# A change to a kernel

A Trainium2 kernel in raw Bass. Each change is traced through the code before it is run; then its result is given, and at the end why.

## The inputs

From the reference program:

~~~python
kernel_name = 'mk_seq_preln_d1_jaxref_r8_15c86d'
~~~

The reference program's inputs, by name, type and shape:

~~~text
L0_attn_x: float32 [32, 256, 128]
L0_attn_W_hg: float32 [384, 128]
L0_attn_b_hg: float32 [384]
L0_attn_W_out: float32 [128, 192]
L0_attn_b_out: float32 [128]
L0_attn_h0: float32 [192]
L0_ffn_ln1_g: float32 [128]
L0_ffn_ln1_b: float32 [128]
L0_ffn_ln2_g: float32 [128]
L0_ffn_ln2_b: float32 [128]
L0_ffn_Wq: float32 [128, 128]
L0_ffn_Wk: float32 [128, 128]
L0_ffn_Wv: float32 [128, 128]
L0_ffn_Wo: float32 [128, 128]
L0_ffn_Wg: float32 [128, 8]
L0_ffn_W1: float32 [8, 128, 512]
L0_ffn_b1: float32 [8, 512]
L0_ffn_W2: float32 [8, 512, 128]
L0_ffn_b2: float32 [8, 128]
~~~

## The kernel

This version passes the check below. Parts that the changes do not touch are left out, as marked.

~~~python
from contextlib import ExitStack
import numpy as np
import concourse.bass as bass
from concourse import mybir
ALU = mybir.AluOpType
ACT = mybir.ActivationFunctionType
AX = mybir.AxisListType
F32 = mybir.dt.float32
F16 = mybir.dt.float16
I32 = mybir.dt.int32
U32 = mybir.dt.uint32
P = 128
D = 128
NB, SL = 32, 256
T = NB * SL
NT = T // P
NG = NT // 4
NO = NT // 8
DI = 192
HC = DI // 2
HK = 64
NCH = DI // HK
H, DH = 16, 8
# ... lines 24 to 30 stand in the diff
BLK0 = [0]
for q0, q1 in zip(SEQ0, SEQ0[1:]):
    BLK0.append(BLK0[-1] + 2 * (q1 - q0) * SL // BS + NE - 1)
NBLK = BLK0[-1]
HN, HBLK = TILE0[1], BLK0[1]
EPS = 1e-5
MUL = 32.0
BIG = 3.0e38
C_ID = 0
C_TRI = C_ID + P
C_KEY = C_TRI + P
C_END = C_KEY + NE
def constants():
    c = np.zeros((P, C_END), np.float32)
    c[:, C_ID:C_ID + P] = np.eye(P)
    c[:, C_TRI:C_TRI + P] = np.triu(np.ones((P, P)), 1)
    c[:, C_KEY:C_KEY + NE] = NE - np.arange(NE)
    blocks = np.arange(NBLK, dtype=np.float32)[None]
    edge = np.zeros((4, 4, 2, SL), np.float16)
    edge[:, :, 1, :] = MUL
    return c, edge.reshape(4, -1), blocks
def layer_kernel(nc, x, w_hg, b_hg, w_out, b_out, h0, g1, be1, g2, be2, wq, wk, wv, wo, wg, w1, b1,
# ... lines 53 to 55 left out
    xs = nc.dram_tensor("expert_in", (NBLK * BS, 2 * D), F16, kind="Internal").ap()
    ys = nc.dram_tensor("expert_out", (NBLK * BS, D), F32, kind="Internal").ap()
    hl_dram = nc.dram_tensor("qk_parts", (NB, P, 4, SL), F16, kind="Internal").ap()
    ctx = ExitStack()
    with ctx:
        def sb(name, shape, dt=F32):
            return ctx.enter_context(nc.sbuf_tensor(name, shape, dt))
        def sem(name):
            return ctx.enter_context(nc.semaphore(name))
        bank = [ctx.enter_context(nc.psum_tensor(f"bank{k}", [P, 512], F32)) for k in range(8)]
# ... lines 66 to 68 left out
        ones = sb("ones", [P, P])
        X = sb("X", [P, NT, D])
        HT = sb("HT", [P, T])
# ... lines 72 to 74 left out
        MHL = HT[:, :].bitcast(F16).rearrange("p (n d) -> p n d", d=2 * D)
# ... lines 76 to 99 left out
        VA = [sb(f"VA{s}", [P, 16, 64]) for s in range(2)]
        arena = sb("arena", [P, 8640])
        at = [0]
        def view(n, dt=F32):
            words = n if dt == F32 else n // 2
            v = arena[:, at[0]:at[0] + words]
            at[0] += words
            assert at[0] <= 8640
            return v if dt == F32 else v.bitcast(dt)
# ... lines 109 to 113 left out
        w3h, w3l = (view(3 * D, F16).rearrange("p (a d) -> p a d", a=3) for _ in range(2))
# ... lines 115 to 121 left out
        bo_hi = zflat[:, 7040:7040 + D // 2].bitcast(F16)
        ot = [view(NCH * 512).rearrange("p (c t) -> p c t", c=NCH) for _ in range(2)]
        zero = view(512)
        at[0] = 0
        hl = [view(2 * 4 * SL, F16).rearrange("p (b c t) -> p b c t", b=2, c=4) for _ in range(2)]
        htg = [view(2 * 512, F16).rearrange("p (c t) -> p c t", c=2) for _ in range(2)]
        at[0] = 0
        PT = [view(512) for _ in range(8)]
        CT = view(512).rearrange("p (a t) -> p a t", a=2)
        nmax = [view(2 * H).rearrange("p (t h) -> p t h", t=2) for _ in range(2)]
        nmt = [view(SL, F16)[0:H, :] for _ in range(2)]
        rden = view(2 * H).rearrange("p (t h) -> p t h", t=2)
        CN = view(2 * D).rearrange("p (t d) -> p t d", t=2)
        CNT = view(SL)
        at[0] = 0
# ... lines 137 to 143 stand in the diff
        tot, off, nblk, endb = (view(NE) for _ in range(4))
        cnts = view(2 * NE)
        blkc = view(HBLK * NE)[0:1, :].rearrange("p (b e) -> p b e", e=NE)
        blkf = sb("blkf", [1, HBLK])
        blke = sb("blke", [1, NBLK], I32)
        cntn = sb("cntn", [P, NE], I32)
        idx = sb("idx", [P, 2, NT], U32)
        wts = sb("wts", [P, 2, NT])
        at[0] = 0
        XT = [view(2 * BS, F16).rearrange("p (c t) -> p c t", c=2) for _ in range(4)]
        G32 = [view(FC * BS) for _ in range(2)]
        GH, GL = ([QK[s][:, 2 * k:2 * k + 2, :, :].rearrange("p a b t -> p (a b t)") for s in range(4)]
                  for k in range(2))
        YB = [view(2 * D).rearrange("p (h d) -> p h d", h=2) for _ in range(2)]
        at[0] = 0
        gat = [Z, MH]
        ob = [view(4 * D).rearrange("p (n d) -> p n d", n=4) for _ in range(2)]
        cmb = view(4 * D).rearrange("p (n d) -> p n d", n=4)
# ... lines 162 to 168 left out
        x_in = [sem(f"x_in{k}") for k in range(NO)]
# ... lines 170 to 172 left out
        rows_clear = sem("rows_clear")
# ... lines 174 to 231 left out
        x3_ready = sem("x3_ready")
# ... lines 233 to 242 left out
        lg_read = sem("lg_read")
        cnt_read = sem("cnt_read")
# ... lines 245 to 248 left out
        mh_ready = sem("mh_ready")
# ... lines 250 to 252 left out
        cnt_sum = sem("cnt_sum")
        dif_ready = sem("dif_ready")
        exp6 = sem("exp6")
# ... lines 256 to 262 stand in the diff
        b1_done = sem("b1_done")
        b1_added = sem("b1_added")
        w1_own = sem("w1_own")
        id_ready = sem("id_ready")
        up_done = sem("up_done")
        gelu_done = sem("gelu_done")
        gl_ready = sem("gl_ready")
# ... lines 270 to 276 stand in the diff
        gh_own = sem("gh_own")
# ... lines 278 to 284 stand in the diff
        def group_at(b):
            j, g = divmod(b, 4)
            return 2 * j + g if b >= 0 and g < 2 and j < LAST else None
# ... lines 288 to 291 left out
            return buf[:, 4 * i:4 * i + 4, :]
        def octet(buf, j):
            return buf[:, 8 * j:8 * j + 8, :]
# ... lines 295 to 307 stand in the diff
            for b in range(4 * end, NBLK):
                body(b, b % 4)
        def exists(b):
            return not isinstance(b, int) or 0 <= b < NBLK
        block = ctx.enter_context(nc.Block())
        @block.sync
        def _(sp):
            def load_x(j):
                sp.dma_start(octet(X, j), x_tok[:, 8 * j:8 * j + 8, :]).then_inc(x_in[j], 16)
            def par(dst, src):
                sp.dma_start(dst, src, allow_slow_non_contiguous=True).then_inc(params_in, 16)
            def per_channel(h, col, src):
                for c, lo, hi, u, at_ in ((0, 0, 64, 0, 0), (1, 64, 96, 0, 0), (1, 0, 32, 1, 32), (2, 32, 96, 1, 0)):
                    par(col[64 * h + at_:64 * h + at_ + hi - lo, :, c:c + 1], src[lo:hi, u::2])
            def more(dst, src):
                sp.dma_start(dst, src).then_inc(more_in, 16)
            load_x(0)
            sp.dma_start(cst[:, :], const).then_inc(const_in, 16)
            load_x(1)
            sp.dma_start(whg_in, w_hg).then_inc(hg_in, 16)
            load_x(2)
            load_x(3)
            for k, src in enumerate((wq, wk, wv)):
                sp.dma_start(w3_in[:, k, :], src).then_inc(qkv_in, 16)
            load_x(4)
            load_x(5)
            sp.wait_ge(preset, 2)
            for r in range(4):
                sp.dma_start(bo32[32 * r:32 * r + 1, :], b_out).then_inc(bout_in, 16)
# ... lines 337 to 342 left out
            for k, src in enumerate((g1, be1, g2, be2)):
                par(aff[:, k:k + 1], src)
# ... lines 345 to 347 left out
            more(b1s[:, :], b1)
            more(b2b[:, :, :], b2.rearrange("(a e) d -> a e d", a=1).broadcast_to([P, NE, D]))
            sp.wait_ge(x_in[NO - 1], 16)
            sp.wait_ge(zero_ready, 1)
            rows = NBLK * BS // P
            xz = xs.rearrange("(p r) d -> p (r d)", r=rows)
            for k in range(rows * D // 512):
                sp.dma_start(xz[:, 1024 * k:1024 * k + 1024], zero.bitcast(F16)).then_inc(rows_clear, 16)
            sp.wait_ge(qk_zero, 4)
            for s in range(4):
                sp.dma_start(QK[s][31::32, :, :, :].rearrange("j g c t -> j (g c t)"), const_sel).then_inc(edge_in, 16)
            def load_qk(n):
                k = n // 2
                sp.wait_ge(hl_out[k % 2], 16 * (k // 2 + 1))
                if n >= 4:
                    sp.wait_ge(st_done, 16 * (n - 4) + 16)
                else:
                    sp.wait_ge(edge_in, 64)
                for r, (q, k) in enumerate(((0, 2), (1, 2), (0, 3))):
                    sp.dma_start(QK[n % 4][r::4, :, :, :], hl_dram[n, :, q:k + 1:k - q, :]
                                 .rearrange("(m g) c t -> m g c t", g=4)).then_inc(qk_in[n % 4], 16)
            for i in range(NG):
                sp.wait_ge(hi_ready, i + 1)
                sp.wait_ge(lo_ready, i + 1)
                sp.dma_start(hl_dram[2 * i:2 * i + 2].rearrange("b p c t -> p b (c t)"),
# ... lines 373 to 375 left out
            def load_max(n):
                sp.wait_ge(nmt_ready, n + 1)
                sp.dma_start(QK[n % 4][31::32, :, 0, :], nmt[n % 2])\
                  .then_inc(nmt_in[n % 4], 16)
            def load_weight(k):
                if k >= 2:
                    sp.wait_ge(wsplit, 2 * (k - 1))
                e = k % NE
                if k < NE:
                    sp.dma_start(wst[k % 2][:, :], w1[e]).then_inc(wst_in[k % 2], 16)
# ... lines 386 to 389 left out
            for n in range(1, NB):
                if n + 2 < NB:
# ... lines 392 to 397 left out
            def store_block(b, s):
                sp.wait_ge(yb_ready, b + 1)
                sp.dma_start(ys[bass.ds(b * BS, BS), :].rearrange("(h p) d -> p h d", p=P), YB[s])\
                  .then_inc(yb_out[s], 16)
            def load_block(b, q):
                sp.dma_start_transpose(XT[q], xs[bass.ds(b * BS, BS), :]).then_inc(xt_in[q], 16)
            def blocks_io(b, q):
                if exists(b + 7):
                    sp.wait_ge(up_done, b + 4)
                    load_block(b + 7, (q + 3) % 4)
                store_block(b, q % 2)
            sp.wait_ge(lg_done, 2 * NO)
            sp.wait_ge(scattered[0], 32 * HN)
            for b in range(7):
# ... lines 412 to 418 stand in the diff
            for s in range(2):
                sp.wait_ge(o_out[s], 16 * NG // 2)
        @block.gpsimd
        def _(pool):
# ... lines 423 to 427 left out
            def scaled(dst, src, j, n, t):
                return nc.gpsimd.tensor_scalar(dst, src, rr[j % 2][:, n, t:t + 1], nmr[j % 2][:, n, t:t + 1],
                                               ALU.mult, ALU.add)
# ... lines 431 to 435 left out
            def normed1(j):
# ... lines 437 to 439 left out
                for t in range(4, 8):
                    last = scaled(xh[j % 2][:, t, :], X[:, 8 * j + t, :], j, 0, t)
                last.then_inc(xh1p, 1)
            nc.gpsimd.memset(bo32, 0.0).then_inc(preset, 1)
            nc.gpsimd.memset(zero, 0.0).then_inc(zero_ready, 1)
# ... lines 445 to 448 left out
            nc.gpsimd.memset(ones[:, :], 1.0).then_inc(ones_ready, 1)
# ... lines 450 to 457 left out
            for j in range(NO):
# ... lines 459 to 464 left out
                if j == 3:
                    pool.wait_ge(whg_ready, 1)
                    nc.gpsimd.tensor_tensor(whg[:, 1, :], whg_in, whg[:, 0, :], ALU.subtract).then_inc(whg_ready, 1)
                if j == 4:
# ... lines 469 to 471 left out
                    for h in range(2):
# ... lines 473 to 475 left out
                        nc.gpsimd.tensor_tensor(bo16[64 * h + 32:64 * h + 33, 0, :], bo32[64 * h + 32:64 * h + 33, :],
                                                bo_hi[64 * h + 32:64 * h + 33, :], ALU.subtract).then_inc(bout_ready, 1)
# ... lines 478 to 494 left out
            nc.gpsimd.tensor_tensor(w3l[:, :, :], w3[:, :, :], w3h[:, :, :], ALU.subtract).then_inc(w3_ready, 1)
# ... lines 496 to 509 left out
            def zed(i):
                j, k = i // 2, 4 * (i % 2) + 3
                scaled(Z[:, 4 * i + 3, :], X[:, 4 * i + 3, :], j, 0, k).then_inc(z_pool, 1)
# ... lines 513 to 516 left out
            pool.wait_ge(scan_done, 2 * NCH * NO)
# ... lines 518 to 525 left out
            def expand(b):
# ... lines 527 to 529 left out
                src = V32[:, 2 * b:2 * b + 2, :].rearrange("p k (h e d) -> p (k h) e d", e=2, d=DH)
                dst = VA[b % 2][:, :, :].rearrange("p a c -> p (a c)")
                for gg in range(2):
                    last = nc.gpsimd.tensor_copy(
                        VA[b % 2][:, :, 48 * gg:48 * gg + DH], src[:, :, gg, :])
                    last.then_inc(va_ready, 1)
            def split_weight(k):
                e, src = k % NE, wst[k % 2][:, :]
                if k < NE:
                    whi, wlo = w1h[:, e, :], w1l[:, e, :]
                else:
                    src = src.rearrange("p (c d) -> p c d", d=D)
                    whi, wlo = w2p[:, e, :, 0, :], w2p[:, e, :, 1, :]
                pool.wait_ge(wst_in[k % 2], 16 * (k // 2 + 1))
                if k < NE:
                    pool.wait_ge(b1_done, k + 1)
                    nc.gpsimd.tensor_scalar(src, src, aff[:, 2:3], 1.0, ALU.mult, ALU.mult).then_inc(w1_own, 1)
                    pool.wait_ge(w1_own, k + 1)
                nc.gpsimd.tensor_copy(whi, src).then_inc(wsplit, 1)
                pool.wait_ge(wsplit, 2 * k + 1)
                nc.gpsimd.tensor_tensor(wlo, src, whi, ALU.subtract).then_inc(wsplit, 1)
            pool.wait_ge(rows_clear, 16 * (NBLK * BS // 512))
            expand(0)
            expand(1)
            def small5(op, *args):
                op(*args).then_inc(ln5_own, 1)
            def moments5(j):
                T_, S_ = nc.gpsimd.tensor_tensor, nc.gpsimd.tensor_scalar
# ... lines 558 to 560 left out
                small5(T_, ssum[:, :], mom[:, :, 1], mom[:, :, 4], ALU.add)
                small5(T_, sdif[:, :], mom[:, :, 1], mom[:, :, 4], ALU.subtract)
                small5(T_, sm2[:, :], mom[:, :, 2], mom[:, :, 5], ALU.add)
                pool.wait_ge(ln5_own, 7 * j + 3)
                small5(S_, mean[0][:, :], ssum[:, :], 0.5, 0.0, ALU.mult, ALU.add)
                small5(T_, sq[:, :], sdif[:, :], sdif[:, :], ALU.mult)
                pool.wait_ge(ln5_own, 7 * j + 5)
                small5(S_, sq[:, :], sq[:, :], D / 4.0, 0.0, ALU.mult, ALU.add)
                pool.wait_ge(ln5_own, 7 * j + 6)
                small5(T_, sq[:, :], sm2[:, :], sq[:, :], ALU.add)
                pool.wait_ge(ln5_own, 7 * j + 7)
                S_(vv[0][:, 0, :], sq[:, :], 1.0 / D, EPS, ALU.mult, ALU.add).then_inc(norm5, 1)
                pool.wait_ge(norm5, j + 1)
                T_(rr[0][:, 0, :], vv[0][:, 0, :], mhalf[:, 0, :], ALU.pow).then_inc(rs5, 1)
            def normed5(j, g):
                pool.wait_ge(rs5, j + 1)
                if j >= 2:
                    pool.wait_ge(tp5, 2 * j - 2)
                    pool.wait_ge(mh_ready, j - 1)
                for t in range(4 * g, 4 * g + 4):
                    last = nc.gpsimd.tensor_scalar(xh[j % 2][:, t, :], Z[:, 8 * j + t, :], mean[0][:, t:t + 1],
                                                   rr[0][:, 0, t:t + 1], ALU.subtract, ALU.mult)
                last.then_inc(xh5, 1)
            def hi5(j):
                pool.wait_ge(va_ready, 2 * (4 * j + 4))
                pool.wait_ge(xh5, 2 * j + 2)
                nc.gpsimd.tensor_copy(octet(MHL, j)[:, :, 0:D], xh[j % 2][:, :, :]).then_inc(hi5_ready, 1)
            def lo5(j):
                pool.wait_ge(hi5_ready, j + 1)
                nc.gpsimd.tensor_tensor(octet(MHL, j)[:, :, D:2 * D], xh[j % 2][:, :, :], octet(MHL, j)[:, :, 0:D],
                                        ALU.subtract).then_inc(mh_ready, 1)
            def base(j):
# ... lines 593 to 599 stand in the diff
            def scatter_due(before):
                i = sent[0]
                if i < 2 * HN and scatter_step(i) < before:
                    if i == 0:
                        pool.wait_ge(mh_ready, OCT0[1])
                        pool.wait_ge(idx_ready, 1)
                    pool.wait_ge(st_done, min(scatter_step(i), 16 * NB - 1) + 1)
# ... lines 607 to 610 left out
            for b in range(2, NB + 1):
                if b < NB:
# ... lines 613 to 615 left out
                j, phase = divmod(b - 6, 4)
# ... lines 617 to 627 left out
                if 0 <= j < OCT0[1] and phase == 2:
                    base(j)
                while scatter_due(due):
                    pass
            for _ in range(5):
                scatter_due(32 * NB)
            pool.wait_ge(norm_last, 1)
            nc.gpsimd.tensor_tensor(rr[1][:, 0, :], vv[1][:, 0, :], mhalf[:, 0, :], ALU.pow).then_inc(rs_last, 1)
            for _ in range(4):
                scatter_due(32 * NB)
# ... lines 638 to 646 stand in the diff
                        pool.wait_ge(down_done, ahead * (HBLK - 10) // (2 * (NT - HN) - 8) + 1)
                    scatter(n, k)
# ... lines 649 to 664 stand in the diff
        @block.scalar
        def _(act):
            def copy(dst, src):
                return nc.scalar.activation(dst, src, ACT.Copy)
            def normed1(j):
# ... lines 670 to 672 left out
                for t in range(4):
                    last = nc.scalar.activation(xh[j % 2][:, t, :], X[:, 8 * j + t, :], ACT.Identity,
# ... lines 675 to 682 left out
            for s in range(2, 4):
                qk = QK[s][:, :, :, :].rearrange("p g c t -> p (g c t)")
                for k in range(4):
                    last = copy(qk[:, 512 * k:512 * k + 512], zero)
# ... lines 687 to 733 left out
            act.wait_ge(scan_done, 2 * NCH * NO)
# ... lines 735 to 766 left out
            def exp_gate(part):
                act.wait_ge(dif_ready, part + 1)
                n = TILE0[part + 1] - TILE0[part]
                nc.scalar.activation(w_2[:, 0:n], dif[:, 0:n], ACT.Exp).then_inc(exp6, 1)
            for s in range(2):
                act.wait_ge(hl_out[s], 16 * NG // 2)
            max_evac(0)
            for b in range(NB + 1):
                for c in range(16):
                    if b < NB:
# ... lines 777 to 784 stand in the diff
                        max_evac(b + 1)
                    if b > 0 and c == 10:
                        cnt_evac(b - 1)
            act.wait_ge(nmr5, 1)
            act.wait_ge(tp5, 2 * LAST - 2)
            act.wait_ge(mh_ready, LAST - 1)
# ... lines 791 to 795 left out
                act.wait_ge(tp5, 2 * LAST + g + 1)
                nc.scalar.activation(MT_last[g], bank[g][:, :], ACT.Identity, bias=aff[:, 3:4], scale=aff[:, 2:3])\
                    .then_inc(mt_ready, 1)
# ... lines 799 to 805 stand in the diff
                e = act.value_load(blke[0:1, bass.ds(b, 1)], min_val=0, max_val=NE - 1)
                act.wait_ge(up_done, b + 1)
                used(act, gl_ready, b - 1)
                for c in range(FC):
                    last = nc.scalar.activation(G32[s][:, BS * c:BS * c + BS],
                                                bank[2 + 2 * s + c // 2][:, BS * (c % 2):BS * (c % 2) + BS],
                                                ACT.Gelu_apprx_tanh, bias=b1s[:, bass.ds(e * FC + c, 1)])
                last.then_inc(gelu_done, 1)
                used(act, down_done, b - 3)
                act.wait_ge(gelu_done, b + 1)
                copy(GH[q][:, 0:2 * BS], G32[s][:, 0:2 * BS]).then_inc(gh_act, 1)
# ... lines 817 to 823 stand in the diff
            count = [0]
            def own(ins):
                ins.then_inc(dve_own, 1)
# ... lines 827 to 834 left out
            def moments(j, done, second=False):
                s = j % 2
                V.tensor_tensor(ssum[:, :], mom[:, :, 1], mom[:, :, 4], ALU.add)
                V.tensor_tensor(sdif[:, :], mom[:, :, 1], mom[:, :, 4], ALU.subtract)
                own(V.tensor_tensor(sm2[:, :], mom[:, :, 2], mom[:, :, 5], ALU.add))
                settled()
                V.tensor_scalar(mean[s][:, :], ssum[:, :], 0.5, None, ALU.mult)
                own(V.scalar_tensor_tensor(sq[:, :], sdif[:, :], D / 4.0, sdif[:, :], ALU.mult, ALU.mult))
                settled()
                own(V.tensor_tensor(sq[:, :], sm2[:, :], sq[:, :], ALU.add))
# ... lines 845 to 847 left out
                V.tensor_scalar(vv[s][:, 0, :], sq[:, :], 1.0 / D, EPS, ALU.mult, ALU.add).then_inc(done, 1)
# ... lines 849 to 868 left out
            for j in range(NO):
# ... lines 870 to 874 left out
                if j == NO - 2:
                    dve.wait_ge(params_in, 16 * NPAR)
                    V.tensor_scalar(bh2[:, 0, :], bhg[:, 0, :], 0.5, None, ALU.add)
                    V.tensor_scalar(bh2[:, 1, :], bhg[:, 1, :], -1.0, None, ALU.mult).then_inc(bias_ready, 1)
# ... lines 879 to 889 left out
            def product(u):
# ... lines 891 to 893 left out
                V.tensor_tensor(zg[s], zg[s], gv[s], ALU.mult).then_inc(v_ready, 1)
            def scans(u):
# ... lines 896 to 899 left out
                for b in range(2):
                    t = slice(SL * b, SL * b + SL)
                    V.tensor_tensor_scan(ot[j % 2][:, c, t], ag[s][:, t], zg[s][:, t], h0g[:, c:c + 1],
                                         ALU.mult, ALU.add).then_inc(scan_done, 1)
            def add_y(j):
                dve.wait_ge(y_done, j + 1)
                for h in range(2):
                    x = tiles(X, 2 * j + h)
                    V.tensor_tensor(x, bank[6 - 2 * (j % 2) + h][:, :].rearrange("p (n d) -> p n d", d=D),
                                    x, ALU.add).then_inc(x1_ready, 1)
# ... lines 910 to 928 left out
            def lo3(i):
                dve.wait_ge(ht_hi, i + 1)
                V.scalar_tensor_tensor(htg[i % 2][:, 1, :], htg[i % 2][:, 0, :], -1.0, bank[6 + i % 2][:, :],
                                       ALU.mult, ALU.add).then_inc(ht_lo, 1)
# ... lines 933 to 956 left out
            def max_chunk(u):
# ... lines 958 to 961 left out
                V.tensor_reduce(nmax[n % 2][:, :, 4 * j + g],
                                bank[u % 3][:, :].rearrange("p (q t) -> p q t", q=2),
                                AX.X, ALU.max, negate=True).then_inc(max_done, 1)
            def b1_add(k):
                dve.wait_ge(b1_done, k + 1)
                dve.wait_ge(more_in, 48)
                V.tensor_tensor(b1s[:, FC * k:FC * k + FC], b1s[:, FC * k:FC * k + FC],
                                bank[7][:, 256 + FC * k:256 + FC * k + FC], ALU.add).then_inc(b1_added, 1)
            def ctx_norm(b):
                dve.wait_ge(ctt_done, b + 1)
                src = bank[6][:, :].rearrange("p (t h r) -> p t h r", t=2, r=16)
                V.reciprocal(rden, src[:, :, :, DH]).then_inc(den_ready, 1)
# ... lines 974 to 976 left out
                V.tensor_tensor(CN.rearrange("p t (h d) -> p t h d", d=DH), src[:, :, :, 0:DH],
                                rden[:, :, :, None].broadcast_to([P, 2, H, DH]), ALU.mult).then_inc(cn_ready, 1)
            def ctx_add(b):
                dve.wait_ge(wo_done, b + 1)
                z2 = Z[:, 2 * b:2 * b + 2, :]
                V.tensor_tensor(z2, bank[7][:, 0:2 * D].rearrange("p (n d) -> p n d", d=D), z2, ALU.add)\
                    .then_inc(x3_ready, 1)
            def stat5(j, t):
                if t == 0:
                    dve.wait_ge(x3_ready, 4 * j + 4)
                    if j:
                        dve.wait_ge(norm5, j)
                last = V.bn_stats(mom[:, t, :], Z[:, 8 * j + t, :])
                if t == 7:
# ... lines 991 to 997 stand in the diff
                own(ins)
                settled()
            def by_tile(v):
                return v.rearrange("p (n e) -> p n e", e=NE)
            def by_expert(v):
# ... lines 1003 to 1043 stand in the diff
                dve.wait_ge(cnt_read, part + 1)
                yield
                step(V.tensor_scalar(cntn[:, :], cnts[:, 0:NE], float(BS - 1), None, ALU.add))
                yield
                step(V.tensor_scalar(cntn[:, :], cntn[:, :], BS.bit_length() - 1, None, ALU.logical_shift_right))
                yield
                step(V.tensor_copy(nblk, cntn[:, :]))
                yield
                step(V.tensor_tensor_scan(endb, ones[:, 0:NE], nblk, float(BLK0[part]), ALU.mult, ALU.add))
                yield
                step(V.tensor_tensor(off, endb, nblk, ALU.subtract))
# ... lines 1055 to 1065 stand in the diff
                    yield
                    last = V.tensor_copy(idx[:, q, of_tiles], df)
                    if q == 0:
                        yield
                last.then_inc(idx_ready, 1)
                yield
                step(V.tensor_tensor(blkc[:, 0:nb, :], blkn[:, of_blocks, None].broadcast_to([1, nb, NE]),
                                     endb[0:1, None, :].broadcast_to([1, nb, NE]), ALU.is_ge))
                yield
                step(V.tensor_reduce(blkf[:, 0:nb], blkc[:, 0:nb, :], AX.X, ALU.add))
                yield
                V.tensor_scalar(blke[:, of_blocks], blkf[:, 0:nb], float(NE - 1), None, ALU.min).then_inc(tab_ready, 1)
                yield
                dve.wait_ge(exp6, part + 1)
                step(V.tensor_scalar(w_1, w_2, 1.0, None, ALU.add))
                yield
                step(V.reciprocal(wts[:, 0, of_tiles], w_1))
                yield
                V.tensor_tensor(wts[:, 1, of_tiles], w_2, wts[:, 0, of_tiles], ALU.mult).then_inc(route_done, 1)
# ... lines 1085 to 1091 stand in the diff
                for c in range(16):
                    if 16 * b + c + LEAD < 16 * NB:
                        max_chunk(16 * b + c + LEAD)
                    if stats_at(b) is not None and c < 8:
                        stat5(stats_at(b), c)
                    if c == 5 and 2 <= b < 2 + NE:
                        if group_at(b - 7) is not None:
                            dve.wait_ge(lg_done, group_at(b - 7) + 1)
# ... lines 1100 to 1113 stand in the diff
            stats(LAST, Z)
            moments(LAST, norm_last)
            dve.wait_ge(rs_last, 1)
            V.scalar_tensor_tensor(nmr[s][:, 0, :], mean[s][:, :], -1.0, rr[s][:, 0, :], ALU.mult, ALU.mult)\
                .then_inc(nmr5, 1)
            dve.wait_ge(tp5, 2 * LAST - 2)
            dve.wait_ge(mh_ready, LAST - 1)
            for t in range(4, 8):
                last = V.tensor_scalar(xh[s][:, t, :], Z[:, 8 * LAST + t, :], mean[s][:, t:t + 1],
# ... lines 1123 to 1131 stand in the diff
                used(dve, down_done, b - 3)
                V.tensor_copy(GH[q][:, 2 * BS:], G32[q % 2][:, 2 * BS:]).then_inc(gh_own, 1)
                dve.wait_ge(gh_act, b + 1)
                dve.wait_ge(gh_own, b + 1)
                V.tensor_tensor(GL[q], G32[q % 2], GH[q], ALU.subtract).then_inc(gl_ready, 1)
            def y_out(b, s):
                e = dve.value_load(blke[0:1, bass.ds(b, 1)], min_val=0, max_val=NE - 1)
                dve.wait_ge(down_done, b + 1)
                used(dve, yb_out[s], 8 * (b - s))
                parts = bank[6 + s][:, :].rearrange("p (h k d) -> p h k d", h=2, k=2)
                bias = b2b[:, bass.ds(e, 1), :].broadcast_to([P, 2, D])
                V.tensor_tensor(YB[s], parts[:, :, 1, :], bias, ALU.add).then_inc(y_own, 1)
                dve.wait_ge(y_own, b + 1)
                V.tensor_tensor(YB[s], parts[:, :, 0, :], YB[s], ALU.add).then_inc(yb_ready, 1)
            def experts(b, q):
                if exists(b - 1):
                    y_out(b - 1, (q + 1) % 2)
# ... lines 1149 to 1155 stand in the diff
                    dve.wait_ge(gat_in[0], 32 * HN)
                else:
                    dve.wait_ge(gat_in[1 + i - GRP0[1]], 32 * 4)
                used(dve, comb, i)
                for t in range(4):
                    n = 4 * i + t
                    last = V.scalar_tensor_tensor(cmb[:, t, :], gat[0][:, n, :], wts[:, 0, n:n + 1],
                                                  X[:, n, :], ALU.mult, ALU.add)
# ... lines 1164 to 1167 left out
                for t in range(4):
                    n = 4 * i + t
                    last = V.scalar_tensor_tensor(ob[i % 2][:, t, :], gat[1][:, n, :], wts[:, 1, n:n + 1],
                                                  cmb[:, t, :], ALU.mult, ALU.add)
                last.then_inc(comb, 1)
        @block.tensor
        def _(pe):
            def mm(dst, lhsT, rhs, start=True, stop=True):
                return nc.tensor.matmul(dst, lhsT, rhs, start=start, stop=stop)
            def transposes(bk, src, t0):
# ... lines 1178 to 1212 left out
            def y_piece(j, t):
# ... lines 1214 to 1218 left out
                for c in range(-1, NCH):
                    for h in range(2):
                        r = slice(HK * h, HK * h + HK)
                        dst = bank[6 - 2 * (j % 2) + h][:, d]
# ... lines 1223 to 1256 left out
            pe.wait_ge(x1_ready, NG - 2)
            pe.wait_ge(scan_done, 2 * NCH * NO)
            for i in range(NG + 1):
                if i < NG:
                    tp3_step(i)
                if i == 2:
                    pe.wait_ge(x1_ready, NG)
# ... lines 1264 to 1315 left out
            def max_t(n):
                pe.wait_ge(max_done, 16 * n + 16)
                if n > 0:
                    pe.wait_ge(nmt_ready, n)
                    pe.wait_ge(x3_ready, max(n - 2, 0))
# ... lines 1321 to 1323 left out
            def b1_shift(k, half):
                if half == 0:
                    pe.wait_ge(wst_in[k % 2], 16 * (k // 2 + 1))
                    pe.wait_ge(x3_ready, k + 1)
# ... lines 1328 to 1364 left out
            def counts(part, dst):
                pe.wait_ge(tot_ready, part + 1)
                mm(dst[:, 0:NE], ones[:, 0:P], tot)
                mm(dst[:, NE:2 * NE], cst[:, C_TRI:C_TRI + P], tot).then_inc(cnt_sum, 1)
            pe.wait_ge(lo_ready, NG - 1)
            pe.wait_ge(v3_ready, NG - 1)
# ... lines 1371 to 1374 left out
            pe.wait_ge(lo_ready, NG)
            pe.wait_ge(v3_ready, NG)
            for t in range(16 * NB + 16):
                b, c = t // 16, t % 16
                if b < NB:
                    scores(t, t + LEAD, True, t + LEAD < 16 * NB)
                if c % 4 == 2 and 6 <= t < 16 * NB + 6:
                    pv((t - 6) // 4)
                if c < 2 and 2 <= b < 2 + NE:
                    b1_shift(b - 2, c)
                if c in (3, 4) and group_at(b - 7) is not None:
# ... lines 1386 to 1394 stand in the diff
                    ctx_t(b - 1)
                if b + 1 < NB and c == 8:
                    if 2 <= b < 2 + NE:
# ... lines 1398 to 1405 stand in the diff
                if b > 0 and c == 12:
                    ctx_o(b - 1, b + 1 < NB)
                if c == 13 and group_at(b - 6) is not None:
                    tp5_group(group_at(b - 6))
            pe.wait_ge(x3_ready, NB)
            pe.wait_ge(xh5a, 1)
            transposes(bank[0], xh[LAST % 2], 0).then_inc(tp5, 1)
            pe.wait_ge(xh5d, 1)
# ... lines 1414 to 1422 stand in the diff
            def up_part(w, e, c):
                return w[:, bass.ds(e, 1), P * c:P * c + P].rearrange("p a f -> p (a f)")
            def up(b, q, e):
                for c in range(FC):
                    dst = bank[2 + 2 * (q % 2) + c // 2][:, BS * (c % 2):BS * (c % 2) + BS]
                    mm(dst, up_part(w1h, e, c), XT[q][:, 0, :], stop=False)
                    yield
                    mm(dst, up_part(w1h, e, c), XT[q][:, 1, :], start=False, stop=False)
                    yield
                    last = mm(dst, up_part(w1l, e, c), XT[q][:, 0, :], start=False)
                    if c < FC - 1:
                        yield
                last.then_inc(up_done, 1)
                yield
            def down(b, q, e):
                for h in range(2):
                    dst = bank[6 + q % 2][:, 2 * P * h:2 * P * h + 2 * P]
                    for c in range(FC):
                        x = slice(BS * c + P * h, BS * c + P * h + P)
                        w = w2p[:, bass.ds(e, 1), c, :, :].rearrange("p a k d -> p (a k d)")
                        mm(dst, GH[q][:, x], w, start=c == 0, stop=False)
                        yield
                        w = w2p[:, bass.ds(e, 1), c, 0, :].rearrange("p a d -> p (a d)")
                        last = mm(dst[:, 0:P], GL[q][:, x], w, start=False, stop=c == FC - 1)
                        if h == 0 or c < FC - 1:
                            yield
                last.then_inc(down_done, 1)
                yield
            known = {}
            def experts(b):
# ... lines 1453 to 1465 left out
                for turn in range(12):
                    for _ in zip(range(1), ups):
                        pass
# ... lines 1469 to 1476 stand in the diff
def kernel(**inputs):
    import concourse.bacc as bacc
    from concourse.bass_utils import run_bass_kernel_spmd
# ... lines 1480 to 1512 left out
~~~

## The check

Each version is built for the chip and then run in the instruction-level simulator with its race detector on. The run must end, and the outputs must be finite and agree with the reference within bounds. A version can fail by a data race, a semaphore race, a deadlock, NaN or inf, wrong values, a read of memory that it has not written, or a refusal by the build. The simulator fills memory that was never written with NaN and refuses most reads of bytes that still belong to an earlier tile. The race detector takes semaphore waits and drains, with what follows from them, as order. Queue order serves between TensorE's matmuls and transposes, except in the row-tile case below; on another engine it does not order a compute instruction's write after an earlier compute instruction's read, whatever the distance. It also counts as data races, when nothing orders them, two engines on one PSUM bank and 32-partition quadrant, reads included; two matmuls from different row tiles of one tiling mode into one bank and quadrant; and two Pool instructions in which different Q7 cores both read or both write the same 16 partitions, the cores being counted from each operand's start partition. A wait on an engine's compute instruction covers its earlier compute instructions. Most reads of SBUF or PSUM bytes last written under another tensor's name are refused, padding included.

## Change 1, to the kernel above

~~~diff
--- before.py
+++ after.py
@@ -24,7 +24,8 @@
 NE, F = 8, 512
 FC = F // P
 BS = 256
-SEQ0 = [0, NB // 2, NB]
+SEQ0 = [0, 16, 24, NB]
+NP = len(SEQ0) - 1
 TILE0 = [q * SL // P for q in SEQ0]
 GRP0 = [q // 2 for q in SEQ0]
 OCT0 = [q // 4 for q in SEQ0]
@@ -137,7 +138,7 @@
         MT_last = [view(512) for _ in range(2)]
         at[0] = 5472
         MT = view(512)
-        lgs = [view(HN * NE) for _ in range(2)]
+        lgs = [view((t1 - t0) * NE) for t0, t1 in zip(TILE0, TILE0[1:])]
         key, oh1, oh2, l2, cum = (view(HN * NE) for _ in range(5))
         by_token = [view(HN) for _ in range(9)]
         w_2, dif = by_token[5:7]
@@ -256,7 +257,7 @@
         idx_ready = sem("idx_ready")
         tab_ready = sem("tab_ready")
         route_done = sem("route_done")
-        scattered = [sem(f"scattered{k}") for k in range(2)]
+        scattered = [sem(f"scattered{k}") for k in range(NP)]
         xt_in = [sem(f"xt_in{k}") for k in range(4)]
         x7_ready = sem("x7_ready")
         hi5_ready = sem("hi5_ready")
@@ -270,7 +271,7 @@
         down_done = sem("down_done")
         yb_ready = sem("yb_ready")
         yb_out = [sem(f"yb_out{k}") for k in range(2)]
-        gat_in = [sem(f"gat_in{k}") for k in range(1 + GRP0[2] - GRP0[1])]
+        gat_in = [sem(f"gat_in{k}") for k in range(1 + NG - GRP0[1])]
         comb = sem("comb")
         o_out = [sem(f"o_out{k}") for k in range(2)]
         den_ready = sem("den_ready")
@@ -278,7 +279,8 @@
         gh_act = sem("gh_act")
         cmb_own = sem("cmb_own")
         NPAR = 24
-        ROUTE0 = SEQ0[1] + 4
+        ROUTE = [q + 4 for q in SEQ0[1:]]
+        ROUTE0 = ROUTE[0]
         LAST = NO - 1
         def stats_at(b):
             return (b - 5) // 4 if b >= 5 and (b - 5) % 4 == 0 and (b - 5) // 4 < LAST else None
@@ -295,13 +297,16 @@
         def used(eng, sem_, n):
             if not isinstance(n, int) or n >= 1:
                 eng.wait_ge(sem_, n)
-        def blocks(eng, first, body, second_part=None):
+        def part_of(tile):
+            return sum(tile >= t for t in TILE0[1:-1])
+        def blocks(eng, first, body, next_part=None):
             for b in range(first, 4):
                 body(b, b % 4)
-            cut, end = (HBLK - 7) // 4, NBLK // 4 - 2
-            for r0, r1 in ((1, cut), (cut, end)) if second_part else ((1, end),):
-                if second_part and r0 == cut:
-                    second_part()
+            end = NBLK // 4 - 2
+            cuts = [(BLK0[p] - 7) // 4 for p in range(1, NP)] if next_part else []
+            for p, (r0, r1) in enumerate(zip([1] + cuts, cuts + [end])):
+                if p:
+                    next_part(p)
                 with eng.Fori(r0, r1) as r:
                     for q in range(4):
                         body(4 * r + q, q)
@@ -412,7 +417,7 @@
                 if b >= 4:
                     sp.wait_ge(up_done, b - 3)
                 load_block(b, b % 4)
-            blocks(sp, 0, blocks_io, second_part=lambda: sp.wait_ge(scattered[1], 32 * (NT - HN)))
+            blocks(sp, 0, blocks_io, next_part=lambda p: sp.wait_ge(scattered[p], 32 * (TILE0[p + 1] - TILE0[p])))
             for i in range(NG):
                 sp.wait_ge(comb, i + 1)
                 sp.dma_start(out_tok[:, 4 * i:4 * i + 4, :], ob[i % 2]).then_inc(o_out[i % 2], 16)
@@ -593,7 +598,7 @@
                 nc.gpsimd.tensor_tensor(octet(X, j), octet(X, j), octet(Z, j), ALU.add).then_inc(base_ready, 1)
             def scatter(n, k):
                 pool.indirect_dma_start(xs, bass.IndirectOffsetOnAxis(idx[:, k, n:n + 1], 0),
-                                        MHL[:, n, :], None).then_inc(scattered[n // HN], 16)
+                                        MHL[:, n, :], None).then_inc(scattered[part_of(n)], 16)
             def scatter_step(i):
                 return 16 * (ROUTE0 + 4) + i * 12 // 5
             sent = [0]
@@ -638,9 +643,10 @@
             lo5(LAST)
             while scatter_due(32 * NB):
                 pass
-            pool.wait_ge(mh_ready, NO)
-            pool.wait_ge(idx_ready, 2)
             for n in range(HN, NT):
+                if n in TILE0:
+                    pool.wait_ge(mh_ready, OCT0[part_of(n) + 1])
+                    pool.wait_ge(idx_ready, part_of(n) + 1)
                 for k in range(2):
                     ahead = 2 * (n - HN) + k - 8
                     if ahead >= 0:
@@ -649,16 +655,14 @@
                 if (n - HN) % 4 == 3 and 8 <= n - HN < 24:
                     base(OCT0[1] + (n - HN - 8) // 4)
             pool.wait_ge(base_ready, NO)
-            pool.wait_ge(scattered[0], 32 * HN)
-            pool.wait_ge(scattered[1], 32 * (NT - HN))
-            for part in range(2):
+            for p in range(NP):
+                pool.wait_ge(scattered[p], 32 * (TILE0[p + 1] - TILE0[p]))
+            for part in range(NP):
                 for s in range(2):
                     pool.wait_ge(yb_out[s], 16 * ((BLK0[part + 1] + 1 - s) // 2))
                 for n in range(TILE0[part], TILE0[part + 1]):
                     done = gat_in[1 + (n - HN) // 4 if part else 0]
                     for k in range(2):
-                        if part == 0:
-                            pool.wait_ge(down_done, HBLK + (2 * n + k) * (HBLK - 2) // (2 * HN) + 1)
                         pool.indirect_dma_start(gat[k][:, n, :], None, ys[0:BS * BLK0[part + 1], :],
                                                 bass.IndirectOffsetOnAxis(idx[:, k, n:n + 1], 0))\
                             .then_inc(done, 16)
@@ -777,8 +781,9 @@
                         exp_step(16 * b + c)
                     if c == 0 and group_at(b - 7) is not None:
                         mt_evac(group_at(b - 7))
-                    if c == 2 and b == ROUTE0 + 2:
-                        exp_gate(0)
+                    for part in range(NP - 1):
+                        if c == 2 and b == ROUTE[part] + 2:
+                            exp_gate(part)
                     if b > 0 and c == 3:
                         ctx_evac(b - 1)
                     if b + 1 < NB and c == 9:
@@ -799,7 +804,7 @@
             act.wait_ge(xh5a, 1)
             act.wait_ge(xh5d, 1)
             copy(octet(MHL, LAST)[:, :, 0:D], xh[LAST % 2][:, :, :]).then_inc(hi5_ready, 1)
-            exp_gate(1)
+            exp_gate(NP - 1)
             act.wait_ge(tab_ready, 1)
             def gelu(b, q):
                 s = q % 2
@@ -817,7 +822,7 @@
             def experts(b, q):
                 if exists(b + 2):
                     gelu(b + 2, (q + 2) % 4)
-            blocks(act, -2, experts, second_part=lambda: act.wait_ge(tab_ready, 2))
+            blocks(act, -2, experts, next_part=lambda p: act.wait_ge(tab_ready, p + 1))
         @block.vector
         def _(dve):
             V = nc.vector
@@ -991,7 +996,8 @@
                     last.then_inc(st5, 1)
             def read_logits(k):
                 dve.wait_ge(lg_done, k + 1)
-                part, g = divmod(k, 2 * OCT0[1])
+                part = part_of(4 * k)
+                g = k - GRP0[part]
                 V.tensor_copy(lgs[part][:, 4 * NE * g:4 * NE * g + 4 * NE], bank[7][:, 288:288 + 4 * NE])\
                     .then_inc(lg_read, 1)
             def step(ins):
@@ -1003,41 +1009,43 @@
                 return v.rearrange("p (e n) -> p e n", e=NE)
             def route(part):
                 nt, nb = TILE0[part + 1] - TILE0[part], BLK0[part + 1] - BLK0[part]
-                lg, ohs, dst, prd = lgs[part], lgs[part], l2, key
-                m1, m2, r1, r2, w_1, w_2, dif, d1f, d2f = by_token
+                lg, ohs = lgs[part], lgs[part]
+                key_, oh1_, oh2_, l2_, cum_ = (v[:, 0:NE * nt] for v in (key, oh1, oh2, l2, cum))
+                dst, prd = l2_, key_
+                m1, m2, r1, r2, w_1, w_2, dif_, d1f, d2f = (v[:, 0:nt] for v in by_token)
                 of_tiles = slice(TILE0[part], TILE0[part + 1])
                 of_blocks = slice(BLK0[part], BLK0[part + 1])
-                sums = bank[4][:, 0:2 * NE] if part else bank[7][:, 320:320 + 2 * NE]
+                sums = bank[4][:, 0:2 * NE] if part == NP - 1 else bank[7][:, 320:320 + 2 * NE]
                 def over_e(v):
                     return v[:, :, None].broadcast_to([P, nt, NE])
                 keys = cst[:, None, C_KEY:C_KEY + NE].broadcast_to([P, nt, NE])
-                if not part:
-                    dve.wait_ge(lg_read, 2 * OCT0[1])
+                if part < NP - 1:
+                    dve.wait_ge(lg_read, GRP0[part + 1])
                 dve.wait_ge(ones_ready, 1)
                 dve.wait_ge(more_in, 48)
-                for src, oh, m, r in ((lg, oh1, m1, r1), (l2, oh2, m2, r2)):
+                for src, oh, m, r in ((lg, oh1_, m1, r1), (l2_, oh2_, m2, r2)):
                     step(V.tensor_reduce(m, by_tile(src), AX.X, ALU.max))
                     yield
-                    step(V.tensor_tensor(by_tile(key), by_tile(src), over_e(m), ALU.is_equal))
+                    step(V.tensor_tensor(by_tile(key_), by_tile(src), over_e(m), ALU.is_equal))
                     yield
-                    step(V.tensor_tensor(by_tile(key), by_tile(key), keys, ALU.mult))
+                    step(V.tensor_tensor(by_tile(key_), by_tile(key_), keys, ALU.mult))
                     yield
-                    step(V.tensor_reduce(r, by_tile(key), AX.X, ALU.max))
+                    step(V.tensor_reduce(r, by_tile(key_), AX.X, ALU.max))
                     yield
-                    step(V.tensor_tensor(by_tile(oh), by_tile(key), over_e(r), ALU.is_equal))
+                    step(V.tensor_tensor(by_tile(oh), by_tile(key_), over_e(r), ALU.is_equal))
                     yield
                     if src is lg:
-                        step(V.scalar_tensor_tensor(l2, oh1, -BIG, lg, ALU.mult, ALU.add))
+                        step(V.scalar_tensor_tensor(l2_, oh1_, -BIG, lg, ALU.mult, ALU.add))
                         yield
-                V.tensor_tensor(dif, m2, m1, ALU.subtract).then_inc(dif_ready, 1)
-                yield
-                step(V.tensor_tensor(by_expert(ohs).rearrange("p e n -> p n e"), by_tile(oh1), by_tile(oh2), ALU.add))
+                V.tensor_tensor(dif_, m2, m1, ALU.subtract).then_inc(dif_ready, 1)
+                yield
+                step(V.tensor_tensor(by_expert(ohs).rearrange("p e n -> p n e"), by_tile(oh1_), by_tile(oh2_), ALU.add))
                 yield
                 V.tensor_reduce(tot, by_expert(ohs), AX.X, ALU.add).then_inc(tot_ready, 1)
                 yield
-                step(V.tensor_tensor_scan(cum, ones[:, 0:1].broadcast_to([P, NE * nt]), ohs, 0.0, ALU.mult, ALU.add))
-                yield
-                step(V.tensor_tensor(cum, cum, ohs, ALU.subtract))
+                step(V.tensor_tensor_scan(cum_, ones[:, 0:1].broadcast_to([P, NE * nt]), ohs, 0.0, ALU.mult, ALU.add))
+                yield
+                step(V.tensor_tensor(cum_, cum_, ohs, ALU.subtract))
                 yield
                 dve.wait_ge(cnt_sum, part + 1)
                 V.tensor_copy(cnts, sums).then_inc(cnt_read, 1)
@@ -1055,11 +1063,11 @@
                 yield
                 step(V.scalar_tensor_tensor(off, off, float(BS), cnts[:, NE:2 * NE], ALU.mult, ALU.add))
                 yield
-                step(V.tensor_tensor(off, off, by_expert(cum)[:, :, 0], ALU.subtract))
-                yield
-                step(V.tensor_tensor(by_expert(dst), by_expert(cum), off[:, :, None].broadcast_to([P, NE, nt]), ALU.add))
-                yield
-                for q, (oh, df) in enumerate(((oh1, d1f), (oh2, d2f))):
+                step(V.tensor_tensor(off, off, by_expert(cum_)[:, :, 0], ALU.subtract))
+                yield
+                step(V.tensor_tensor(by_expert(dst), by_expert(cum_), off[:, :, None].broadcast_to([P, NE, nt]), ALU.add))
+                yield
+                for q, (oh, df) in enumerate(((oh1_, d1f), (oh2_, d2f))):
                     step(V.tensor_tensor(by_tile(prd), by_tile(oh), by_expert(dst).rearrange("p e n -> p n e"), ALU.mult))
                     yield
                     step(V.tensor_reduce(df, by_tile(prd), AX.X, ALU.add))
@@ -1085,7 +1093,7 @@
                 for done in (idx_ready, tab_ready, route_done):
                     dve.wait_ge(done, part + 1)
                 yield
-            first_route = route(0)
+            routes = [route(part) for part in range(NP - 1)]
             for u in range(LEAD):
                 max_chunk(u)
             for b in range(NB + 1):
@@ -1100,14 +1108,16 @@
                         b1_add(b - 2)
                     if c == 6 and group_at(b - 7) is not None:
                         read_logits(group_at(b - 7))
-                    if 16 * ROUTE0 + 6 <= 16 * b + c < 16 * ROUTE0 + 22 or 16 * ROUTE0 + 37 <= 16 * b + c < 16 * NB:
-                        next(first_route, None)
+                    for r0, rest in zip(ROUTE, routes):
+                        if 16 * r0 + 6 <= 16 * b + c < 16 * r0 + 22 or 16 * r0 + 37 <= 16 * b + c < 16 * r0 + 64:
+                            next(rest, None)
                     if b > 0 and c == 6:
                         ctx_norm(b - 1)
                     if b > 0 and c == 13:
                         ctx_add(b - 1)
-            for _ in first_route:
-                pass
+            for rest in routes:
+                for _ in rest:
+                    pass
             s = LAST % 2
             dve.wait_ge(x3_ready, NB)
             dve.wait_ge(norm5, LAST)
@@ -1123,9 +1133,9 @@
                                        rr[s][:, 0, t:t + 1], ALU.subtract, ALU.mult)
             last.then_inc(xh5d, 1)
             dve.wait_ge(lg_done, 2 * NO)
-            step(V.tensor_copy(lgs[1][:, NE * (HN - 8):NE * HN], bank[2][:, 0:8 * NE]))
+            step(V.tensor_copy(lgs[NP - 1][:, -8 * NE:], bank[2][:, 0:8 * NE]))
             dve.wait_ge(lg_read, 2 * LAST)
-            for _ in route(1):
+            for _ in route(NP - 1):
                 pass
             def split(b, q):
                 dve.wait_ge(gelu_done, b + 1)
@@ -1149,7 +1159,7 @@
                 if exists(b + 2):
                     split(b + 2, (q + 2) % 4)
             blocks(dve, -2, experts)
-            y_out(NBLK - 1, 1)
+            y_out(NBLK - 1, (NBLK - 1) % 2)
             dve.wait_ge(base_ready, NO)
             for i in range(NG):
                 if i < GRP0[1]:
@@ -1386,9 +1396,10 @@
                     pe.wait_ge(x3_ready, b - 1)
                     pe.wait_ge(lg_read, group_at(b - 7))
                     logits(group_at(b - 7), bank[7][:, 288:288 + 4 * NE], MT, range(2 * c - 6, 2 * c - 4))
-                if c == 3 and b == ROUTE0 + 2:
-                    pe.wait_ge(x3_ready, b - 1)
-                    counts(0, bank[7][:, 320:320 + 2 * NE])
+                for part in range(NP - 1):
+                    if c == 3 and b == ROUTE[part] + 2:
+                        pe.wait_ge(x3_ready, b - 1)
+                        counts(part, bank[7][:, 320:320 + 2 * NE])
                 if b > 0 and c == 5:
                     if group_at(b - 7) is not None:
                         pe.wait_ge(mt_ready, group_at(b - 7) + 1)
@@ -1398,8 +1409,8 @@
                         pe.wait_ge(b1_added, b - 1)
                     if group_at(b - 7) is not None:
                         pe.wait_ge(lg_read, group_at(b - 7) + 1)
-                    if b == ROUTE0 + 2:
-                        pe.wait_ge(cnt_read, 1)
+                    if b - 2 in ROUTE:
+                        pe.wait_ge(cnt_read, ROUTE.index(b - 2) + 1)
                     max_t(b + 1)
                 if b > 0 and c == 9:
                     ctx_n(b - 1)
@@ -1414,9 +1425,9 @@
             transposes(bank[1], xh[LAST % 2], 4).then_inc(tp5, 1)
             for g in range(2):
                 logits(2 * LAST + g, bank[2][:, 4 * NE * g:4 * NE * g + 4 * NE], MT_last[g])
-            counts(1, bank[4][:, 0:2 * NE])
+            counts(NP - 1, bank[4][:, 0:2 * NE])
             pe.wait_ge(tab_ready, 1)
-            pe.wait_ge(cnt_read, 2)
+            pe.wait_ge(cnt_read, NP)
             pe.wait_ge(wsplit, 4 * NE)
             def expert_of(b):
                 return pe.value_load(blke[0:1, bass.ds(b, 1)], min_val=0, max_val=NE - 1)
@@ -1469,8 +1480,8 @@
                     for _ in zip(range(1 + turn % 2), downs):
                         pass
                     if turn == 4 and exists(b + 4):
-                        if b + 4 == HBLK:
-                            pe.wait_ge(tab_ready, 2)
+                        if b + 4 in BLK0:
+                            pe.wait_ge(tab_ready, BLK0.index(b + 4) + 1)
                         known[b + 4] = expert_of(b + 4)
             for b in range(-3, NBLK):
                 experts(b)
~~~

### Trace

1. The diff in order, no judgement.
- `SEQ0 = [0, 16, 24, NB]`, `NP`: three parts, which changes `TILE0`, `GRP0`, `OCT0`, `BLK0`, `NBLK`.
- `lgs` sized per part.
- `scattered` has NP semaphores; `gat_in` is re-expressed; `ROUTE` is a list.
- `part_of`, and `blocks` with several cuts; the sync queue waits on `scattered[p]`.
- Pool: the scatter semaphore, `mh_ready`/`idx_ready` waits inside the loop, gathers over NP parts, a `down_done` wait removed.
- ScalarE: `exp_gate` per part, `tab_ready` per cut.
- VectorE: `read_logits` indices, sliced `route`, two routes in the main loop, last logits slice, last `y_out` slot.
- TensorE: `counts` per part in bank 7 or 4, `cnt_read` and `tab_ready` waits.

2. Constants. NB=32, SL=256, BS=256, NE=8. `TILE0`=[0,32,48,64], `GRP0`=[0,8,12,16], `OCT0`=[0,4,6,8]. Blocks per part: 2·16+7=39, 2·8+7=23, 23. `BLK0`=[0,39,62,85], so NBLK goes from 78 to 85. HN=32 and HBLK=39 stay.

3. Space. `lgs` takes 256+128+128=512 words, the same as 2·256. `blkc` holds 39 blocks and the later parts need 23. `blke` grows by 28 bytes. `gat_in` has 1+16-8=9, as before, and one semaphore is added. Closed.

4. Route timing. Does a route start before its logits? Group 11 has j=5, g=1, so it is read at b=28, c=6, t=454. `16 * r0 + 6` with r0=28 is also 454, and `read_logits` precedes `next` in the body; `dve.wait_ge(lg_read, GRP0[part + 1])` waits for 12. Sixteen calls (t=454 to 469) reach the end of the `cum_` subtraction. `counts(1, ...)` is issued at b=30, c=3 (t=483), and the route resumes at t=485 on `cnt_sum` 2. From there 21 calls remain against 27 slots (485 to 511). Part 0 likewise ends inside 357 to 383, before 454, so the shared `key`, `cum`, `tot` and `cnts` are not interleaved. TensorE waits `cnt_read` 2 at b=30, c=8, after t=485 in VectorE's order, and that copy depends on nothing later. No cycle.

5. The gate. `exp_gate(1)` at b=30, c=2 waits `dif_ready` 2, raised by t=466 or so. Part 0's use of `w_2` ends in `route_done` 1, awaited before part 1 begins on the same VectorE queue. `dif_[0:16]` and `w_2[:, 0:16]` match `n`=16. Closed.

6. The last part. `read_logits` for k=12, 13 gives part 2, g=0, 1. The slice `[:, -8 * NE:]` is columns 64:128, groups 14 and 15. Bank 4 is used by `counts(NP - 1)` and by `sums` when `part == NP - 1`. Same place, so this holds.

7. Loop cuts. `end`=85//4-2=19; cuts are (39-7)//4=8 and (62-7)//4=13. The sync loop loads b+7: at r=8, b=32 loads block 39, just after the wait on `scattered[1]` for 32·16=512. At r=13, b=52 loads 59, and block 62 follows at b=55. The last loop trip has b=75 and loads 82; the tail 76..84 uses `exists`. ScalarE reads `blke` for b+2: r=8 starts at 34, after `tab_ready` 2, and block 62 is read after `tab_ready` 3. TensorE waits when b+4 is 39 or 62. The last `y_out(84, 0)` has 84 mod 2 = 0, while `experts` gives block 83 slot 1. Consistent.

8. Pool. n=32 waits `mh_ready` 6 and `idx_ready` 2; n=48 waits 8 and 3. The gathers wait for all three `scattered` totals (1024, 512, 512) before `MH` is overwritten. The removed `down_done` wait only paced part 0's gathers; `yb_out` at 16·((39+1-s)//2) gives 320 and 304, covering blocks 0..38. For 62: 31 each; for 85: 43 and 42. The ordering survives the removal.

9. Unchanged lines that take NBLK. The clearing of `expert_in`:
`rows = NBLK * BS // P`
`xz = xs.rearrange("(p r) d -> p (r d)", r=rows)`
`for k in range(rows * D // 512):` writes `xz[:, 1024 * k:1024 * k + 1024]`.
Before: rows=156, and 156·128/512=39 chunks exactly, 39·1024=39936=156·256 columns. Now: rows=170, a partition row has 170·256=43520 fp16 columns, and 170·128//512=21760//512=42 (42.5 cut down). 42·1024=43008. The last 512 columns stay unwritten, two rows of 256 per p: DRAM rows 170p+168 and 170p+169, 256 rows in all.
Does the wait then hang? `rows_clear` is awaited at 16·(21760//512)=672=16·42. It passes, so nothing stops there.

10. Are those rows filled by anything else? The only other printed writer of `xs` is `scatter`, which writes one row for each token and expert choice. Part 0 sends 2·32·128=8192 rows into 39·256=9984 slots, leaving 1792 padding rows. The padding lies in at most eight runs: the tail of each expert's last block, the eighth joined to the unused blocks at the end of the part. Some run has at least 1792/8=224 rows. Any 170 consecutive rows contain a residue 168 and 169, so an unwritten pair lies in padding whatever the routing. The same count (5888-4096=1792) holds for parts 1 and 2.

11. Are they read? `load_block` runs `sp.dma_start_transpose(XT[q], xs[bass.ds(b * BS, BS), :])` for each block, padding included. The simulator holds NaN there, so a whole column of `XT[q]` becomes NaN. `up` contracts over partitions, hence that token's column in banks 2 to 5 is NaN, then `G32` through Gelu, `GH`, `GL`, and row by row `YB` and `ys`. Would the outputs stay finite? Gathers use only `idx` of real tokens, and each row is separate in `down`, so the final result is not reached; but NaN stands in the intermediates on every schedule.

12. Weighing. Steps 3 to 8 leave routing, cuts and semaphores ordered. The certain fault is the truncated clear: 42 of 42.5 chunks. It can surface as NaN met on the way, or be reported as a read of unwritten DRAM; since the fill is NaN and compute operands carry it, the first is more likely. The forecast is NaN in the expert phase, with an unwritten read second.

Verdict before the run: it produces NaN or inf (chance of passing: 4 in 100).

### Result

The version produced NaN or inf.

~~~text
NonfiniteError: expert_in has 512 nan elements, 0.78125%
~~~

## Trying a fix

Step 9 of the trace found this fault. `expert_in` is the name of `xs`. The message's 512 NaN elements are the two unwritten rows of 256 in one transposed load, and 512 of 256·256 = 65536 is 0.78125%. The repair must clear the half chunk and have `rows_clear` count it.

~~~diff
--- before.py
+++ after.py
@@ -357,6 +357,7 @@
             rows = NBLK * BS // P
             xz = xs.rearrange("(p r) d -> p (r d)", r=rows)
-            for k in range(rows * D // 512):
-                sp.dma_start(xz[:, 1024 * k:1024 * k + 1024], zero.bitcast(F16)).then_inc(rows_clear, 16)
+            for c in range(0, rows * 2 * D, 1024):
+                n = min(1024, rows * 2 * D - c)
+                sp.dma_start(xz[:, c:c + n], zero[:, 0:n // 2].bitcast(F16)).then_inc(rows_clear, 16)
             sp.wait_ge(qk_zero, 4)
             for s in range(4):
@@ -554,5 +555,5 @@
                 pool.wait_ge(wsplit, 2 * k + 1)
                 nc.gpsimd.tensor_tensor(wlo, src, whi, ALU.subtract).then_inc(wsplit, 1)
-            pool.wait_ge(rows_clear, 16 * (NBLK * BS // 512))
+            pool.wait_ge(rows_clear, 16 * ((NBLK * BS + 511) // 512))
             expand(0)
             expand(1)
~~~

The loop now issues 42 chunks of 1024 columns and one of 512, which is 43520 columns, the whole of a partition row. The Pool waits for (21760+511)//512 = 43 transfers, or 688, so every scatter still follows the whole clear. A left-out wait on `rows_clear` with the old total would be short by one transfer. A second fault in the three-part routing or the unpaced gathers could also have been hidden, but the trace found those ordered, so a pass is likelier. Chance of passing: 80 in 100.

The patched version passed the check.

The pass confirms that clearing all of `expert_in`, with the wait raised to 688, removes the NaN; the patched version was not run on a chip. It cures the fault: the last chunk's 512 columns are written and counted. The three parts, cuts and waits of the change stay, no overlap is given up, and no order is added beyond that one transfer. Loop and wait were changed together, so the run proves neither alone.

## Why change 1 failed

The rule that decides the case is the check's: memory that was never written holds NaN. The shortfall is the code's own: the loop `for k in range(rows * D // 512):` rounds down, and the wait on `rows_clear` rounds down with it. Before the change NBLK was 78, and 78·256/512 is exactly 39, so both divisions were exact and nothing was left over.

On a chip those rows would hold leftovers; they stay in their own columns and rows and the gathers take only token rows, so by the code the outputs are unharmed (not run).

The trace in hindsight. Step 9 decided it, and steps 10 and 11 hold with it: the pair in padding, and the reader. The message places the NaN in `expert_in`, so it was caught in the block that was loaded, ahead of the banks and `ys` that step 11 went on to. That settles the doubt of step 12 between NaN and an unwritten read. The patched version keeps the cuts, waits and removed pacing of steps 4 to 8, and it passed. Step 11's view that outputs stay finite was not run.

To carry over. When a change alters a count, recompute each unchanged floor division that takes it, such as one that sizes a clear or its wait: here 78 blocks divided exactly and 85 did not, and the wait, truncated the same way, kept the shortfall from showing as a hang.
